# Attention block with layer norms and a token-shifted gated feed-forward network

A Trainium2 kernel in raw Bass, and a series of changes to it. Each change is traced through the code, then its result is given.

The kernel walks `SLOTS` slots, one for each pair of heads in each batch, and every engine runs its own stream, all but the sync engine over `kt` from 0 to 7. While slot `s.i` multiplies scores and weighted values on PE, the engines also prepare the next slot's q and k, normalise a token tile for the next batch (`pre`), and finish tiles of earlier batches (`post`, `tail`). Operands are split into a high and a low part: ACT writes the highs of q and k, Pool subtracts to get their lows, and the sync engine moves halves between partitions with `move_q` and `move_k`. Semaphores order all engines; `AHEAD` gives some of them a starting count, and helpers such as `lo_at` and `post_at` turn a slot or tile and a step into a count.

## The inputs

The reference program's inputs, by name, type and shape:

~~~text
L0_attn_x: float32 [8, 1024, 256]
L0_attn_q_w: float32 [16, 64, 256]
L0_attn_q_b: float32 [16, 1, 64]
L0_attn_k_w: float32 [16, 64, 256]
L0_attn_k_b: float32 [16, 1, 64]
L0_attn_v_w: float32 [16, 64, 256]
L0_attn_v_b: float32 [16, 1, 64]
L0_attn_l_w: float32 [256, 1024]
L0_attn_l_b: float32 [1, 256]
L0_ffn_W_r: float32 [256, 256]
L0_ffn_W_k: float32 [256, 256]
L0_ffn_W_v: float32 [256, 256]
L0_ffn_mu_r: float32 [256]
L0_ffn_mu_k: float32 [256]
~~~

## The kernel

This version passes the check below. Parts that the changes do not touch are left out, as marked.

~~~python
from contextlib import ExitStack
import concourse.bass as bass
from concourse import mybir
F32 = mybir.dt.float32
F32R = mybir.dt.float32r
ALU = mybir.AluOpType
ACT = mybir.ActivationFunctionType
AX = mybir.AxisListType
P = 128
HALF = 512
EPS = 1e-5
def attention_ffn_block(nc, x, wqk, bqk, wv, vb, wl, lb, ffn, mu, out, v_scr, c_scr):
    tokens, D = x.shape
    PAIRS = wqk.shape[0] - 1
    HP = PAIRS * P
    Dh = P // 2
    S = 1024
    B = tokens // S
    KT = S // P
    DC = D // P
    SLOTS = B * PAIRS
    assert PAIRS == 8 and KT == 8 and DC == 2 and S == 2 * HALF and B >= 3
# ... lines 23 to 26 left out
    with ExitStack() as ctx:
        def sb(name, shape, dt=F32):
            return ctx.enter_context(nc.sbuf_tensor(name, shape, dt))
        def sem(name):
            return ctx.enter_context(nc.semaphore(name))
# ... lines 32 to 75 left out
        score = [ctx.enter_context(nc.psum_tensor(f"score{h}", [P, S], F32)) for h in range(2)]
        context = ctx.enter_context(nc.psum_tensor("context", [P, S], F32))
        side = [ctx.enter_context(nc.psum_tensor(f"side{j}", [P, HALF], F32)) for j in range(2)]
        def sems(names):
            return [sem(n) for n in names.split()]
# ... lines 81 to 85 left out
        first_moments, first_power, first_norm, first_t, first_high, first_low, first_v, first_out = sems(
            "first_moments first_power first_norm first_t first_high first_low first_v first_out")
        scores_done, context_done, xn_transposed, v_done, qk_done = sems(
            "scores_done context_done xn_transposed v_done qk_done")
        att_done, y_transposed, ffk_done, ffr_done, ffv_done = sems(
            "att_done y_transposed ffk_done ffr_done ffv_done")
        max_done, inv_done, in_step, c_hi_done, post_step, mix_step, tail_step = sems(
            "max_done inv_done in_step c_hi_done post_step mix_step tail_step")
        exp_done, f_done, hi_done, w_hi_done, xt_done, y_step, ff_step, c_out_done = sems(
            "exp_done f_done hi_done w_hi_done xt_done y_step ff_step c_out_done")
        v_scaled_done, lo_first, lo_done, w_lo_done, c_lo_done, ka_lo_done, mix_lo_done = sems(
            "v_scaled_done lo_first lo_done w_lo_done c_lo_done ka_lo_done mix_lo_done")
        rstd_in, rstd_att, rstd_x1, rstd_ff = sems("rstd_in rstd_att rstd_x1 rstd_ff")
        x_in_dma, w_raw_dma, x_res_dma, c_in_dma, v_pair_dma, v_out_dma, q_dma = sems(
# ... lines 100 to 102 left out
        IN = "stats mean norm high low v0 v1".split()
        POST = "bias stats mean norm x1 x1_stats x1_mean y".split()
        MIX = "diff mix high".split()
        TAIL = "square high gate product stats mean norm out".split()
        FF = "relu exp sum".split()
        AHEAD = {
            "pe": ((context_done, 2), (xn_transposed, 1), (v_done, 2), (qk_done, 4), (att_done, 1),
                   (y_transposed, 1), (ffr_done, 1), (ffv_done, 1)),
            "dve": ((in_step, len(IN)), (post_step, len(POST)), (mix_step, len(MIX)), (tail_step, 2 * len(TAIL))),
            "act": ((exp_done, 2), (xt_done, 1), (c_out_done, 1)),
            "pool": ((v_scaled_done, 8), (lo_done, 2), (w_lo_done, 1), (c_lo_done, 1), (ka_lo_done, 1)),
            "sp": ((v_out_dma, 16), (q_dma, 32), (c_out_dma, 16), (out_dma, 16)),
        }
        sp_passed, pool_passed, act_passed, dve_passed = sems("sp_passed pool_passed act_passed dve_passed")
        def exp_at(i, kt, h):
            return i * 16 + (kt * 2 + h + 3)
        def context_at(i, kt):
            return i * 8 + (kt + 3)
        def in_at(i, step):
            return i * len(IN) + (IN.index(step) + 1 + len(IN))
        def post_at(n, step):
            return n * len(POST) + (POST.index(step) + 1 + len(POST))
        def mix_at(n, step):
            return n * len(MIX) + (MIX.index(step) + 1 + len(MIX))
        def tail_at(n, step):
            return n * len(TAIL) + (TAIL.index(step) + 1 + 2 * len(TAIL))
        def ff_at(n, step):
            return n * len(FF) + (FF.index(step) + 1)
        def y_at(n, step):
            return n * 2 + step
        QK = (("k", 0), ("q", 0), ("q", 1), ("k", 1))
        def f_at(n, u):
            return n * 4 + (u + 1)
        def hi_at(n, u):
            return n * 4 + (u + 1)
        def lo_at(n, u):
            return n * 4 + (u + 3)
        def qk_at(n, u):
            return n * 4 + (u + 5)
        def v_at(i, c):
            return i * 2 + (c + 3)
        class Slot:
            def __init__(self, i, b, p, par, qk=True, pre=True, post=True, tail=True, more=True):
                self.i, self.b, self.p, self.par, self.more = i, b, p, par, more
                self.qk, self.pre, self.post, self.tail = qk, pre, post, tail
        def walk(fori, first_tiles, slot, last_slot):
            first_tiles()
            with fori(0, 4) as q:
                for par in range(2):
                    slot(Slot(q * 2 + par, 0, q * 2 + par, par, post=False, tail=False))
            slot(Slot(8, 1, 0, 0, tail=False))
            slot(Slot(9, 1, 1, 1))
            with fori(0, 3) as q:
# ... lines 156 to 165 left out
            slot(Slot(first + 6, B - 1, 6, 0, pre=False))
            slot(Slot(first + 7, B - 1, 7, 1, pre=False, qk=False, more=False))
            last_slot(first, first - 1, None, 1)
            with fori(0, 3) as q:
# ... lines 170 to 173 left out
            last_slot(None, None, SLOTS - 1, 0)
        def halves(c):
            return slice(c * HALF, (c + 1) * HALF)
        def head_rows(h):
            return slice(h * Dh, (h + 1) * Dh)
        raw = e_ring[:, :, :].rearrange("p a c -> p (a c)")
        raw_wl = raw[:, 0:2 * S].rearrange("p (g d) -> p g d", d=D)
        raw_ffn = raw[:, 2 * S:2 * S + 3 * DC * D].rearrange("p (w c) -> p w c", w=3)
        raw_x = raw[:, 2 * S:4 * S].rearrange("p (t d) -> p t d", d=D)
        def first_tile(t):
            return raw_x[:, t, :]
        def first_bank(t, c):
            return side[1 - c][:, :] if t % 2 else context[:, halves(c)]
        SIDE0, SIDE1, LAST_K, LAST_R, LAST_Y = range(5)
        banks = [side[0][:, :], side[1][:, :], context[:, 0:HALF], context[:, HALF:S], score[0][:, 0:HALF]]
        OUT_PARTS = ((0, 2), (2, 5), (5, 8))
        block = ctx.enter_context(nc.Block())
        @block.sync
        def _(sp):
            for s, n in AHEAD["sp"]:
                sp.sem_inc(s, n)
            for g in range(2):
                sp.dma_start(first_tile(slice(4 * g, 4 * g + 4)),
                             x_tiles[4 * g:4 * g + 4].rearrange("n p d -> p n d")).then_inc(first_x_dma[g], 16)
            sp.dma_start(e_ring[:, 0:2, :], wv).then_inc(wv_dma, 16)
            sp.dma_start(v_bias[:, :], vb.partition_broadcast(P)).then_inc(bias_dma, 16)
            sp.dma_start(qk_bias[:, :, :], bqk).then_inc(bias_dma, 16)
            sp.dma_start(l_bias[:, :], lb.partition_broadcast(P)).then_inc(bias_dma, 16)
            sp.dma_start(mu_sb[:, :, :], mu).then_inc(bias_dma, 16)
            def load_x(i):
                sp.wait_ge(xn_transposed, i + 1)
                sp.sem_inc(sp_passed, 1)
                sp.dma_start(x_n[:, :], x_tiles[i + 8]).then_inc(x_in_dma, 16)
            def load_w(n, pair):
                sp.wait_ge(w_lo_done, n + 1)
                sp.sem_inc(sp_passed, 1)
                sp.dma_start(w_raw[:, :, :], wqk[pair]).then_inc(w_raw_dma, 16)
            def store_v(i, b, t):
                sp.wait_ge(in_step, in_at(i, "v1"))
                sp.sem_inc(sp_passed, 1)
                sp.dma_start(v_scr[b, :, :, t, :].rearrange("g p c -> p g c"),
                             v_out[:, :].rearrange("p (g c) -> p g c", c=P)).then_inc(v_out_dma, 16)
            def load_v(i, par):
                sp.wait_ge(v_scaled_done, i * 8)
                sp.sem_inc(sp_passed, 1)
                sp.dma_start(v_pair[:, par, :, :], v_scr_slots[i]).then_inc(v_pair_dma, 16)
            def move_q(n, par):
                sp.wait_ge(lo_done, lo_at(n, 2))
                sp.sem_inc(sp_passed, 1)
                sp.dma_start(q_st[Dh:P, par, 0, :].bitcast(F32), q_lo[0:Dh, :].bitcast(F32)).then_inc(q_dma, 16)
                sp.dma_start(q_st[0:Dh, par, 1, :].bitcast(F32), q_lo[Dh:P, :].bitcast(F32)).then_inc(q_dma, 16)
            def move_k(n, par, c):
                sp.wait_ge(lo_done, lo_at(n, QK.index(("k", c))))
                sp.sem_inc(sp_passed, 1)
                for dst, src in ((k_st, k_sw), (k_sw, k_st)):
                    sp.dma_start(dst[Dh:P, par, 0, halves(c)].bitcast(F32),
                                 src[0:Dh, par, 0, halves(c)].bitcast(F32)).then_inc(k_dma[c], 16)
                    sp.dma_start(dst[0:Dh, par, 1, halves(c)].bitcast(F32),
                                 src[Dh:P, par, 1, halves(c)].bitcast(F32)).then_inc(k_dma[c], 16)
            def load_post(n, par, stored):
                sp.wait_ge(c_lo_done, n + 1)
                sp.sem_inc(sp_passed, 1)
                sp.wait_ge(c_out_dma, stored)
                sp.sem_inc(sp_passed, 1)
                sp.dma_start(c_in[:, :, :], c_scr_tiles[n]).then_inc(c_in_dma, 16)
                sp.wait_ge(tail_step, tail_at(n - 2, "out"))
                sp.sem_inc(sp_passed, 1)
                sp.dma_start(x1[:, par, :], x_tiles[n]).then_inc(x_res_dma, 16)
            def first_tiles():
                load_w(0, 0)
                sp.wait_ge(wv_split, 1)
                sp.dma_start(e_ring[:, 0:2, :], wl).then_inc(wl_dma, 16)
                for t in range(KT):
                    sp.wait_ge(first_out, 2 * t + 2)
                    sp.dma_start(v_scr[0, :, :, t, :].rearrange("g p c -> p g c"),
                                 (v_out, c_out)[t % 2][:, :].rearrange("p (g c) -> p g c", c=P)
                                 ).then_inc(first_v_dma[t % 2], 16)
                sp.wait_ge(first_t, KT)
                sp.dma_start(raw_ffn, ffn).then_inc(ffn_dma, 16)
                for d in first_v_dma:
                    sp.wait_ge(d, 16 * KT // 2)
                load_v(0, 0)
                move_k(0, 0, 0)
                move_q(0, 0)
            def slot(s):
                if s.pre:
                    load_x(s.i)
                if s.qk:
                    load_w(s.i + 1, s.p + 1)
                if s.post:
                    load_post(s.i - 8, s.par, s.b * 128 + 16)
                move_k(s.i, s.par, 1)
                if s.pre:
                    store_v(s.i, s.b + 1, s.p)
                    sp.wait_ge(v_out_dma, s.i * 16 + 32)
                    sp.sem_inc(sp_passed, 1)
                if s.more:
                    load_v(s.i + 1, 1 - s.par)
                if s.qk:
                    move_k(s.i + 1, 1 - s.par, 0)
                    move_q(s.i + 1, 1 - s.par)
            def last_slot(n, a, o, par):
                if n is not None:
                    load_post(n, 1 - par, 16 * SLOTS + 16)
            walk(sp.Fori, first_tiles, slot, last_slot)
            sp.wait_ge(out_dma, 16 * (SLOTS + 1))
            sp.wait_ge(v_out_dma, 16 * (SLOTS - 7))
            sp.wait_ge(c_out_dma, 16 * (SLOTS + 1))
        @block.gpsimd
        def _(pool):
            for s, n in AHEAD["pool"]:
                pool.sem_inc(s, n)
            pool.memset(neg_half[:, :], -0.5)
# ... lines 287 to 293 left out
            pool.wait_ge(pool_ready, 2)
            def low(out, full, high):
                return pool.tensor_tensor(out, full, high.bitcast(F32), ALU.subtract)
            def power(row, sem_, at, done, n):
                pool.wait_ge(sem_, at)
                pool.sem_inc(pool_passed, 1)
                pool.tensor_tensor(var_eps[:, row:row + 1], mean_var[:, row, 1:2], eps[:, :], ALU.add).then_inc(done, 1)
                pool.wait_ge(done, n * 2 + 1)
                pool.sem_inc(pool_passed, 1)
                pool.tensor_tensor(rstd[:, row:row + 1], var_eps[:, row:row + 1], neg_half[:, :],
                                   ALU.pow).then_inc(done, 1)
            def split_w(n):
                pool.wait_ge(w_hi_done, n + 1)
                pool.sem_inc(pool_passed, 1)
                pool.wait_ge(qk_done, qk_at(n - 1, 3))
                pool.sem_inc(pool_passed, 1)
                low(w_lo[:, :, :], w_raw[:, :, :], w_hi[:, :, :]).then_inc(w_lo_done, 1)
            def split_qk(n, par, u):
                pool.wait_ge(hi_done, hi_at(n, u))
                pool.sem_inc(pool_passed, 1)
                kind, c = QK[u]
                if u == 1:
                    pool.wait_ge(q_dma, n * 32 + 32)
                    pool.sem_inc(pool_passed, 1)
                for h, done in enumerate((lo_first, lo_done)):
                    rows = head_rows(h)
                    if kind == "q":
                        low(q_lo[rows, halves(c)], qk_f[rows, u % 2, :],
                            q_st[rows, par, h, halves(c)]).then_inc(done, 1)
                    else:
                        low(k_sw[rows, par, h, halves(c)], qk_f[rows, u % 2, :],
                            k_st[rows, par, h, halves(c)]).then_inc(done, 1)
                    pool.wait_ge(done, n * 4 + (u + 1) if h == 0 else lo_at(n, u))
                    pool.sem_inc(pool_passed, 1)
            def scale_v(s, kt):
                pool.wait_ge(inv_done, s.i * 8 + (kt + 1))
                pool.sem_inc(pool_passed, 1)
                if kt == 0:
                    pool.wait_ge(v_pair_dma, s.i * 16 + 16)
                    pool.sem_inc(pool_passed, 1)
                pool.tensor_tensor(v_scaled[:, kt % 2, :].rearrange("p (h c) -> p h c", h=2),
                                   v_pair[:, s.par, kt, :].rearrange("p (h c) -> p h c", h=2),
                                   e_inv[:, kt % 2, :].unsqueeze(2).broadcast_to([P, 2, Dh]),
                                   ALU.mult).then_inc(v_scaled_done, 1)
            def split_context(n):
                pool.wait_ge(c_hi_done, n + 1)
                pool.sem_inc(pool_passed, 1)
                pool.wait_ge(att_done, n + 1)
                pool.sem_inc(pool_passed, 1)
                low(c_lo[:, :, :], c_in[:, :, :], c_hi[:, :, :]).then_inc(c_lo_done, 1)
            def split_ka(n):
                pool.wait_ge(tail_step, tail_at(n, "high"))
                pool.sem_inc(pool_passed, 1)
                low(ka_lo[:, :, :], k_sq[:, :, :], ka_hi[:, :, :]).then_inc(ka_lo_done, 1)
            def split_mix(n):
                pool.wait_ge(mix_step, mix_at(n, "high"))
                pool.sem_inc(pool_passed, 1)
                low(mix_lo[:, :, :, :], mix[:, :, :, :], mix_hi[:, :, :, :]).then_inc(mix_lo_done, 1)
            def first_tiles():
                for g in range(2):
                    tiles = slice(4 * g, 4 * g + 4)
                    pool.wait_ge(first_moments, 4 * g + 4)
                    pool.tensor_tensor(first_eps[:, tiles].unsqueeze(2), first_mean[:, tiles, 1:2],
# ... lines 357 to 364 left out
            def power_in(i):
                power(LN_IN, in_step, in_at(i, "mean"), rstd_in, i)
            def power_att(n):
                power(LN_ATT, post_step, post_at(n, "mean"), rstd_att, n)
            def power_x1(n):
                power(LN_X1, post_step, post_at(n, "x1_mean"), rstd_x1, n)
            def power_ff(n):
                power(LN_FF, tail_step, tail_at(n, "mean"), rstd_ff, n)
            def slot(s):
                n, o = s.i - 8, s.i - 9
                for kt in range(KT):
                    scale_v(s, kt)
                    if kt == 0 and s.tail:
                        power_att(o)
                    if kt == 0 and s.pre:
                        power_in(s.i)
                    if kt == 1 and s.tail:
                        power_x1(o)
                    if kt == 1:
                        split_qk(s.i, s.par, 3)
                    if kt == 2 and s.qk:
                        split_w(s.i + 1)
                    if kt == 2 and s.post:
                        split_context(n)
                    if kt == 3 and s.tail:
                        split_mix(o)
                    if kt == 5 and s.tail:
                        split_ka(o)
                    if 3 <= kt <= 5 and s.qk:
                        split_qk(s.i + 1, 1 - s.par, kt - 3)
                    if kt == 6 and s.tail:
                        power_ff(o)
            def last_slot(n, a, o, par):
                if a is not None:
                    power_att(a)
                if o is not None:
                    split_ka(o)
                if a is not None:
                    power_x1(a)
                if n is not None:
                    split_context(n)
                if o is not None:
                    power_ff(o)
                if a is not None:
                    split_mix(a)
            walk(pool.Fori, first_tiles, slot, last_slot)
        @block.scalar
        def _(act):
            for s, n in AHEAD["act"]:
                act.sem_inc(s, n)
            act.wait_ge(bias_dma, 64)
            act.activation(qk_bias[:, 0, :], qk_bias[:, 0, :], ACT.Copy, scale=Dh ** -0.5).then_inc(bias_ready, 1)
            act.wait_ge(bias_ready, 1)
            def high_w(n):
                act.wait_ge(w_raw_dma, n * 16 + 16)
                act.wait_ge(qk_done, qk_at(n - 1, 3))
                act.activation(w_hi[:, :, :], w_raw[:, :, :], ACT.Copy).then_inc(w_hi_done, 1)
            def keep_xt(i, buf, t):
                act.wait_ge(in_step, in_at(i, "low"))
                act.sem_inc(act_passed, 1)
                for dst, src in ((xt_hi, xn_hi), (xt_lo, xn_lo)):
                    last = act.activation(dst[:, buf, :, bass.ts(t, P)], src[:, :, :].bitcast(F32), ACT.Copy)
                last.then_inc(xt_done, 1)
            def full_qk(n, pair, u):
                act.wait_ge(qk_done, qk_at(n, u))
                act.wait_ge(lo_done, lo_at(n, u - 2))
                act.sem_inc(act_passed, 1)
                act.activation(qk_f[:, u % 2, :], side[1][:, :], ACT.Identity,
                               bias=qk_bias[:, "qk".index(QK[u][0]), bass.ds(pair, 1)],
                               scale=Dh ** -0.5 if QK[u][0] == "q" else 1.0).then_inc(f_done, 1)
            def high_qk(n, par, u):
                kind, c = QK[u]
                act.wait_ge(f_done, f_at(n, u))
                for h in range(2):
                    last = act.activation((q_st if kind == "q" else k_st)[head_rows(h), par, h, halves(c)],
                                          qk_f[head_rows(h), u % 2, :], ACT.Copy)
                last.then_inc(hi_done, 1)
            def exps(i, kt):
                for h in range(2):
                    act.wait_ge(max_done, i * 16 + (kt * 2 + h + 1))
                    act.wait_ge(context_done, i * 8 + (kt + 1))
                    act.activation(e_ring[:, (2 * kt + h) % 4, :], score[h][:, :], ACT.Exp,
                                   bias=neg_max[:, kt % 2, h:h + 1],
                                   accum_out=e_sum[:, kt % 2, h:h + 1]).then_inc(exp_done, 1)
            def ff_relu(n, bank):
                act.wait_ge(ffk_done, n + 1)
                act.wait_ge(ka_lo_done, n + 1)
                act.activation(k_sq[:, :, :], banks[bank][:, 0:D].rearrange("p (c t) -> p c t", c=DC),
                               ACT.Relu).then_inc(ff_step, 1)
            def ff_gate(n, bank):
                act.wait_ge(ffr_done, n + 2)
                act.wait_ge(tail_step, tail_at(n - 1, "product"))
                act.activation(gate[:, :], banks[bank][:, 0:D], ACT.Exp, scale=-1.0).then_inc(ff_step, 1)
                act.wait_ge(ff_step, ff_at(n, "exp"))
                act.activation(gate[:, :], gate[:, :], ACT.Copy, bias=1.0).then_inc(ff_step, 1)
            def keep_y(n, t, bank):
                act.wait_ge(mix_step, mix_at(n - 1, "mix"))
                act.sem_inc(act_passed, 1)
                act.activation(y_t[:, :, 0:1], y_t[:, :, P:P + 1], ACT.Copy,
                               scale=not_first[:, bass.ds(t, 1)]).then_inc(y_step, 1)
                act.wait_ge(y_transposed, n + 2)
                act.wait_ge(y_step, y_at(n, 1))
                act.activation(y_t[:, :, 1:P + 1], banks[bank][:, 0:D].rearrange("p (c t) -> p c t", c=DC),
                               ACT.Copy).then_inc(y_step, 1)
            def keep_context(i):
                act.wait_ge(context_done, context_at(i, 7))
                act.wait_ge(c_out_dma, i * 16 + 16)
                act.activation(c_out[:, :], context[:, :], ACT.Copy).then_inc(c_out_done, 1)
            def store_context(i, b, p):
                act.wait_ge(c_out_done, i + 2)
                act.dma_start(c_scr[b, :, :, p, :].rearrange("t r c -> r t c"),
                              c_out[:, :].rearrange("r (t c) -> r t c", c=P)).then_inc(c_out_dma, 16)
            def store_out(n):
                act.wait_ge(tail_step, tail_at(n, "out"))
                act.dma_start(out_tiles[n], ff[:, :]).then_inc(out_dma, 16)
            def first_tiles():
# ... lines 481 to 483 left out
                for t in range(KT):
                    act.wait_ge(first_t, t + 1)
                    act.activation(xt_hi[:, 0, :, bass.ts(t, P)],
                                   score[t % 2][:, 0:D].rearrange("p (c t) -> p c t", c=DC),
                                   ACT.Copy).then_inc(first_high, 1)
# ... lines 489 to 500 left out
            def slot(s):
                n, o = s.i - 8, s.i - 9
                for kt in range(KT):
                    if kt == 1:
                        full_qk(s.i, s.p, 3)
                        high_qk(s.i, s.par, 3)
                    if kt == 2 and s.tail:
                        keep_y(o, s.p, SIDE0)
                    if kt == 4 and s.tail:
                        ff_relu(o, SIDE0)
                    if kt == 5 and s.tail:
                        ff_gate(o, SIDE0)
                    if 3 <= kt <= 5 and s.qk:
                        full_qk(s.i + 1, s.p + 1, kt - 3)
                        high_qk(s.i + 1, 1 - s.par, kt - 3)
                    if kt < KT - 1:
                        exps(s.i, kt + 1)
                    elif s.more:
                        exps(s.i + 1, 0)
                    if kt == 1 and s.pre:
                        keep_xt(s.i, (s.b + 1) % 2, s.p)
                    if kt == 1 and s.qk:
                        high_w(s.i + 1)
                keep_context(s.i)
                store_context(s.i, s.b, s.p)
                if s.tail:
                    store_out(o)
            def last_slot(n, a, o, par):
                if o is not None:
                    ff_relu(o, LAST_K)
                    ff_gate(o, LAST_R)
                if a is not None:
                    keep_y(a, a - (SLOTS - 9), LAST_Y)
                if o is not None:
                    store_out(o)
            walk(act.Fori, first_tiles, slot, last_slot)
        @block.vector
        def _(dve):
# ... lines 539 to 541 left out
            def high(out, full):
                return dve.tensor_copy(out, full)
            def low(out, full, high_part):
                return dve.tensor_tensor(out, full, high_part.bitcast(F32), ALU.subtract)
            def moments(row, src, sem_, at_src, at_stats):
# ... lines 547 to 552 left out
            def normalise(out, src, row):
                return dve.tensor_scalar(out, src, mean_var[:, row, 0:1], rstd[:, row:row + 1],
                                         ALU.subtract, ALU.mult)
            def in_moments(i):
                dve.wait_ge(x_in_dma, i * 16 + 16)
                moments(LN_IN, x_n[:, :], in_step, None, in_at(i, "stats"))
            def in_norm(i):
                dve.wait_ge(rstd_in, i * 2 + 2)
                normalise(x_n[:, :], x_n[:, :], LN_IN).then_inc(in_step, 1)
            def in_split(i):
                dve.wait_ge(xn_transposed, i + 2)
                dve.wait_ge(v_done, v_at(i - 1, 1))
                dve.wait_ge(xt_done, i + 1)
                xn = side[0][:, 0:D].rearrange("p (c t) -> p c t", c=DC)
                high(xn_hi[:, :, :], xn).then_inc(in_step, 1)
                dve.wait_ge(in_step, in_at(i, "high"))
                low(xn_lo[:, :, :], xn, xn_hi[:, :, :]).then_inc(in_step, 1)
            def in_v(i, c):
                dve.wait_ge(v_done, v_at(i, c))
                if c == 0:
                    dve.wait_ge(v_out_dma, i * 16 + 16)
                dve.tensor_tensor(v_out[:, halves(c)], side[1 - c][:, :], v_bias[:, halves(c)],
                                  ALU.add).then_inc(in_step, 1)
# ... lines 576 to 580 left out
            def inverse(i, kt):
                dve.wait_ge(exp_done, exp_at(i, kt, 1))
                dve.reciprocal(e_inv[:, kt % 2, :], e_sum[:, kt % 2, :]).then_inc(inv_done, 1)
            def post_high_context(n):
                dve.wait_ge(c_in_dma, n * 16 + 16)
                dve.wait_ge(att_done, n + 1)
                high(c_hi[:, :, :], c_in[:, :, :]).then_inc(c_hi_done, 1)
# ... lines 588 to 592 left out
            def post_residual(n, par):
                dve.wait_ge(rstd_att, n * 2 + 2)
                normalise(att[:, :], att[:, :], LN_ATT).then_inc(post_step, 1)
                dve.wait_ge(x_res_dma, n * 16 + 16)
                dve.wait_ge(post_step, post_at(n, "norm"))
                dve.tensor_tensor(x1[:, par, :], att[:, :], x1[:, par, :], ALU.add).then_inc(post_step, 1)
                moments(LN_X1, x1[:, par, :], post_step, post_at(n, "x1"), post_at(n, "x1_stats"))
            def post_y(n, par):
                dve.wait_ge(rstd_x1, n * 2 + 2)
                normalise(att[:, :], x1[:, par, :], LN_X1).then_inc(post_step, 1)
            def post_mix(n):
                dve.wait_ge(y_step, y_at(n, 2))
                dve.wait_ge(ffr_done, n + 1)
                dve.tensor_tensor(mix[:, 1, :, :], y_t[:, :, 1:P + 1], y_t[:, :, 0:P],
                                  ALU.subtract).then_inc(mix_step, 1)
                dve.wait_ge(mix_step, mix_at(n, "diff"))
                for w in range(2):
                    for c in range(DC):
                        last = dve.scalar_tensor_tensor(mix[:, w, c, :], mix[:, 1, c, :], mu_sb[:, w, c:c + 1],
                                                        y_t[:, c, 0:P], ALU.mult, ALU.add)
                last.then_inc(mix_step, 1)
                dve.wait_ge(mix_step, mix_at(n, "mix"))
                high(mix_hi[:, :, :, :], mix[:, :, :, :]).then_inc(mix_step, 1)
# ... lines 616 to 621 left out
            def tail_gate(n):
                dve.wait_ge(ff_step, ff_at(n, "sum"))
                dve.reciprocal(gate[:, :], gate[:, :]).then_inc(tail_step, 1)
# ... lines 625 to 635 left out
            def first_tiles():
# ... lines 637 to 649 left out
                dve.wait_ge(wv_high, 1)
                low(wv_lo[:, :, :], e_ring[:, 0:2, :], wv_hi[:, :, :]).then_inc(wv_split, 1)
                dve.wait_ge(bias_dma, 64)
                def first_split(t):
                    dve.wait_ge(first_high, t + 1)
                    low(xt_lo[:, 0, :, bass.ts(t, P)], score[t % 2][:, 0:D].rearrange("p (c t) -> p c t", c=DC),
                        xt_hi[:, 0, :, bass.ts(t, P)]).then_inc(first_low, 1)
                first_split(0)
                for t in range(KT):
# ... lines 659 to 662 left out
                    for c in range(2):
                        dve.wait_ge(first_v, 2 * t + c + 1)
                        dve.tensor_tensor((v_out, c_out)[t % 2][:, halves(c)], first_bank(t, c),
                                          v_bias[:, halves(c)], ALU.add).then_inc(first_out, 1)
                dve.wait_ge(weights_high, 2)
                low(wl_lo[:, :, :], raw_wl, wl_hi[:, :, :])
                low(ffn_lo[:, :, :, :].rearrange("p w c d -> p w (c d)"), raw_ffn,
                    ffn_hi[:, :, :, :].rearrange("p w c d -> p w (c d)")).then_inc(weights_split, 1)
                maxima(0, 0)
            def slot(s):
                n, o = s.i - 8, s.i - 9
                for kt in range(KT):
                    inverse(s.i, kt)
                    if kt == 0 and s.tail:
                        post_attention(o)
                    if kt == 0 and s.pre:
                        in_moments(s.i)
                    if kt == 1 and s.pre:
                        in_split(s.i)
                    if kt == 2 and s.pre:
                        in_v(s.i, 0)
                    if kt == 2 and s.post:
                        post_high_context(n)
                    if kt == 3 and s.pre:
                        in_v(s.i, 1)
                    if kt == 6 and s.tail:
                        tail_product(o, SIDE1)
                    if kt == 7 and s.tail:
                        tail_out(o, 1 - s.par)
                    if kt < KT - 1:
                        maxima(s.i, kt + 1)
                    elif s.more:
                        maxima(s.i + 1, 0)
                    if kt == 0 and s.pre:
                        in_norm(s.i)
                    if kt == 0 and s.tail:
                        post_residual(o, 1 - s.par)
                    if kt == 1 and s.tail:
                        post_y(o, 1 - s.par)
                    if kt == 2 and s.tail:
                        post_mix(o)
                    if kt == 4 and s.tail:
                        tail_square(o)
                    if kt == 5 and s.tail:
                        tail_gate(o)
            def last_slot(n, a, o, par):
                if a is not None:
                    post_attention(a)
                if o is not None:
                    tail_square(o)
                if a is not None:
                    post_residual(a, par)
                if n is not None:
                    post_high_context(n)
                if o is not None:
                    tail_gate(o)
                if a is not None:
                    post_y(a, par)
                if o is not None:
                    tail_product(o, SIDE1)
                if a is not None:
                    post_mix(a)
                if o is not None:
                    tail_out(o, 1 - par)
            walk(dve.Fori, first_tiles, slot, last_slot)
        @block.tensor
        def _(pe):
# ... lines 730 to 732 left out
            def take(bank, *freed):
                for done, at in busy[bank]:
                    pe.wait_ge(done, at)
                busy[bank] = list(freed)
            def split_product(out, pairs, first=True, last=True):
                terms = [t for a_hi, a_lo, b_hi, b_lo in pairs
                         for t in ((a_hi, b_hi), (a_hi, b_lo), (a_lo, b_hi))]
                for k, (a, b) in enumerate(terms):
                    mm = pe.matmul(out, a, b, start=first and k == 0, stop=last and k == len(terms) - 1)
                return mm
            def transpose_xn(i):
                take(0, (in_step, in_at(i, "low")))
                pe.wait_ge(in_step, in_at(i, "norm"))
                for c in range(DC):
                    mm = pe.transpose(side[0][:, bass.ts(c, P)], x_n[:, bass.ts(c, P)], ident[:, :])
                mm.then_inc(xn_transposed, 1)
            def project_v(i, c):
                take(1 - c, (in_step, in_at(i, ("v0", "v1")[c])))
                pe.wait_ge(in_step, in_at(i, "low"))
                split_product(side[1 - c][:, :],
                              [(xn_hi[:, k, :], xn_lo[:, k, :], wv_hi[:, k, halves(c)], wv_lo[:, k, halves(c)])
                               for k in range(DC)]).then_inc(v_done, 1)
            def project_qk(n, u):
                take(1, (f_done, f_at(n, u)))
                if u == 0:
                    pe.wait_ge(w_lo_done, n + 2)
                    pe.wait_ge(xt_done, (n // 8) * 8 + 1)
                kind, half = QK[u]
                w = slice(0, P) if kind == "q" else slice(P, 2 * P)
                buf = (n // 8) % 2
                split_product(side[1][:, :],
                              [(w_hi[:, k, w], w_lo[:, k, w], xt_hi[:, buf, k, halves(half)],
                                xt_lo[:, buf, k, halves(half)]) for k in range(DC)]).then_inc(qk_done, 1)
            def scores(i, par, kt):
                if kt == 0:
                    pe.wait_ge(q_dma, i * 32 + 64)
                    pe.wait_ge(k_dma[0], i * 64 + 64)
                if kt == KT // 2:
                    pe.wait_ge(k_dma[1], i * 64 + 64)
                for h in range(2):
                    pe.wait_ge(exp_done, i * 16 + (kt * 2 + h + 1))
                    for c in range(2):
                        for k in (k_st, k_sw):
                            mm = pe.matmul(score[h][:, halves(c)], k[:, par, h, bass.ts(kt, P)],
                                           q_st[:, par, h, halves(c)], start=k is k_st, stop=k is k_sw)
                    mm.then_inc(scores_done, 1)
            def weighted(i, kt):
# ... lines 780 to 782 left out
                for c in range(2):
                    for h in range(2):
                        mm = pe.matmul(context[head_rows(h), halves(c)], v_scaled[:, kt % 2, head_rows(h)],
                                       e_ring[:, (2 * kt + h) % 4, halves(c)], start=kt == 0, stop=kt == KT - 1)
                mm.then_inc(context_done, 1)
            def project_out(n, part):
                if part == 0:
                    take(SIDE0, (post_step, post_at(n, "bias")))
                    pe.wait_ge(c_lo_done, n + 2)
                mm = split_product(side[0][:, 0:D],
                                   [(c_hi[:, g, :], c_lo[:, g, :], wl_hi[:, g, :], wl_lo[:, g, :])
                                    for g in range(*OUT_PARTS[part])], first=part == 0, last=part == 2)
                if part == 2:
                    mm.then_inc(att_done, 1)
            def transpose_y(n, bank):
                take(bank, (y_step, y_at(n, 2)))
                pe.wait_ge(post_step, post_at(n, "y"))
                for c in range(DC):
                    mm = pe.transpose(banks[bank][:, bass.ts(c, P)], att[:, bass.ts(c, P)], ident[:, :])
                mm.then_inc(y_transposed, 1)
            def feed_k(n, bank):
                take(bank, (ff_step, ff_at(n, "relu")))
                pe.wait_ge(mix_lo_done, n + 1)
                for d in range(DC):
                    mm = split_product(banks[bank][:, bass.ts(d, P)],
                                       [(ffn_hi[:, 1, c, bass.ts(d, P)], ffn_lo[:, 1, c, bass.ts(d, P)],
                                         mix_hi[:, 1, c, :], mix_lo[:, 1, c, :]) for c in range(DC)])
                mm.then_inc(ffk_done, 1)
# ... lines 811 to 849 left out
            def slot(s):
                n, o = s.i - 8, s.i - 9
                busy[SIDE0] = [(post_step, post_at(o, "bias")) if s.tail else (in_step, in_at(s.i - 1, "v1"))]
                busy[SIDE1] = [(tail_step, tail_at(o - 1, "product")), (f_done, f_at(s.i, 2))][not s.tail:]
                for kt in range(KT):
                    if kt < KT - 1:
                        scores(s.i, s.par, kt + 1)
                    elif s.more:
                        scores(s.i + 1, 1 - s.par, 0)
                    weighted(s.i, kt)
                    if kt == 0:
                        project_qk(s.i, 3)
                    if kt == 0 and s.pre:
                        transpose_xn(s.i)
                    if kt == 1 and s.pre:
                        project_v(s.i, 0)
                    if kt == 1 and s.tail:
                        transpose_y(o, SIDE0)
                    if kt == 2 and s.pre:
                        project_v(s.i, 1)
                    if 2 <= kt <= 4 and s.qk:
                        project_qk(s.i + 1, kt - 2)
                    if kt == 3 and s.tail:
                        feed_k(o, SIDE0)
                    if kt == 4 and s.tail:
                        feed_r(o, SIDE0)
                    if kt == 5 and s.tail:
                        feed_v(o, SIDE1)
                    if kt >= 5 and s.post:
                        project_out(n, kt - 5)
            def last_slot(n, a, o, par):
                if o is not None:
                    busy[SIDE1] = [(tail_step, tail_at(o - 1, "product"))]
                    busy[LAST_K] = [(ff_step, ff_at(o - 1, "relu")), (c_out_done, SLOTS + 1)]
                    busy[LAST_R] = [(ff_step, ff_at(o - 1, "exp")), (c_out_done, SLOTS + 1)]
                    feed_k(o, LAST_K)
                    feed_r(o, LAST_R)
                    feed_v(o, SIDE1)
                if a is not None:
                    busy[LAST_Y] = [(y_step, y_at(a - 1, 2)), (exp_done, exp_at(SLOTS - 1, KT - 1, 1))]
                    transpose_y(a, LAST_Y)
                if n is not None:
                    busy[SIDE0] = [(post_step, post_at(a, "bias"))]
                    for part in range(3):
                        project_out(n, part)
            walk(pe.Fori, first_tiles, slot, last_slot)
def kernel(**inputs):
# ... lines 897 to 901 left out
    B, S, D = x.shape
    H, Dh, _ = f["attn_q_w"].shape
    pairs, chunks = H * Dh // P, D // P
    def chunked(w):
        return w.T.reshape(chunks, P, -1).transpose(1, 0, 2)
    def by_pair(w):
        return chunked(w.reshape(H * Dh, D)).reshape(P, chunks, pairs, P).transpose(2, 0, 1, 3)
# ... lines 909 to 923 left out
    aps = {k: nc.dram_tensor(f"in_{k}", v.shape, F32, kind="ExternalInput").ap() for k, v in laid.items()}
    out = nc.dram_tensor("out", (B * S, D), F32, kind="ExternalOutput").ap()
    v_scr = nc.dram_tensor("v_scr", (B, pairs, P, S // P, P), F32, kind="Internal").ap()
    c_scr = nc.dram_tensor("c_scr", (B, S // P, P, pairs, P), F32, kind="Internal").ap()
# ... lines 928 to 931 left out
~~~

## The check

Each version is built for the chip and then run in the instruction-level simulator with its race detector on. The run must end, and the outputs must be finite and agree with the reference within bounds. A version can fail by a data race (a PSUM bank conflict among them), a semaphore race, a deadlock, NaN or inf, wrong values, a read of memory that it has not written, or a refusal by the build. The simulator fills memory that was never written with NaN and refuses most reads of bytes that still belong to an earlier tile.

## Change 1, to the kernel above

~~~diff
--- before.py
+++ after.py
@@ -130,7 +130,6 @@
             return n * len(FF) + (FF.index(step) + 1)
         def y_at(n, step):
             return n * 2 + step
-        QK = (("k", 0), ("q", 0), ("q", 1), ("k", 1))
         def f_at(n, u):
             return n * 4 + (u + 1)
         def hi_at(n, u):
@@ -223,7 +222,7 @@
                 sp.dma_start(q_st[Dh:P, par, 0, :].bitcast(F32), q_lo[0:Dh, :].bitcast(F32)).then_inc(q_dma, 16)
                 sp.dma_start(q_st[0:Dh, par, 1, :].bitcast(F32), q_lo[Dh:P, :].bitcast(F32)).then_inc(q_dma, 16)
             def move_k(n, par, c):
-                sp.wait_ge(lo_done, lo_at(n, QK.index(("k", c))))
+                sp.wait_ge(lo_done, lo_at(n, 2 + c))
                 sp.sem_inc(sp_passed, 1)
                 for dst, src in ((k_st, k_sw), (k_sw, k_st)):
                     sp.dma_start(dst[Dh:P, par, 0, halves(c)].bitcast(F32),
@@ -253,8 +252,8 @@
                 for d in first_v_dma:
                     sp.wait_ge(d, 16 * KT // 2)
                 load_v(0, 0)
+                move_q(0, 0)
                 move_k(0, 0, 0)
-                move_q(0, 0)
             def slot(s):
                 if s.pre:
                     load_x(s.i)
@@ -270,8 +269,8 @@
                 if s.more:
                     load_v(s.i + 1, 1 - s.par)
                 if s.qk:
+                    move_q(s.i + 1, 1 - s.par)
                     move_k(s.i + 1, 1 - s.par, 0)
-                    move_q(s.i + 1, 1 - s.par)
             def last_slot(n, a, o, par):
                 if n is not None:
                     load_post(n, 1 - par, 16 * SLOTS + 16)
@@ -311,18 +310,17 @@
             def split_qk(n, par, u):
                 pool.wait_ge(hi_done, hi_at(n, u))
                 pool.sem_inc(pool_passed, 1)
-                kind, c = QK[u]
-                if u == 1:
+                if u == 0:
                     pool.wait_ge(q_dma, n * 32 + 32)
                     pool.sem_inc(pool_passed, 1)
                 for h, done in enumerate((lo_first, lo_done)):
                     rows = head_rows(h)
-                    if kind == "q":
-                        low(q_lo[rows, halves(c)], qk_f[rows, u % 2, :],
-                            q_st[rows, par, h, halves(c)]).then_inc(done, 1)
+                    if u < 2:
+                        low(q_lo[rows, halves(u)], qk_f[rows, u, :],
+                            q_st[rows, par, h, halves(u)]).then_inc(done, 1)
                     else:
-                        low(k_sw[rows, par, h, halves(c)], qk_f[rows, u % 2, :],
-                            k_st[rows, par, h, halves(c)]).then_inc(done, 1)
+                        low(k_sw[rows, par, h, halves(u - 2)], qk_f[rows, u - 2, :],
+                            k_st[rows, par, h, halves(u - 2)]).then_inc(done, 1)
                     pool.wait_ge(done, n * 4 + (u + 1) if h == 0 else lo_at(n, u))
                     pool.sem_inc(pool_passed, 1)
             def scale_v(s, kt):
@@ -378,11 +376,11 @@
                         power_att(o)
                     if kt == 0 and s.pre:
                         power_in(s.i)
-                    if kt == 1 and s.tail:
+                    if kt == 0 and s.tail:
                         power_x1(o)
                     if kt == 1:
                         split_qk(s.i, s.par, 3)
-                    if kt == 2 and s.qk:
+                    if kt == 1 and s.qk:
                         split_w(s.i + 1)
                     if kt == 2 and s.post:
                         split_context(n)
@@ -430,13 +428,12 @@
                 act.wait_ge(lo_done, lo_at(n, u - 2))
                 act.sem_inc(act_passed, 1)
                 act.activation(qk_f[:, u % 2, :], side[1][:, :], ACT.Identity,
-                               bias=qk_bias[:, "qk".index(QK[u][0]), bass.ds(pair, 1)],
-                               scale=Dh ** -0.5 if QK[u][0] == "q" else 1.0).then_inc(f_done, 1)
+                               bias=qk_bias[:, u // 2, bass.ds(pair, 1)],
+                               scale=Dh ** -0.5 if u < 2 else 1.0).then_inc(f_done, 1)
             def high_qk(n, par, u):
-                kind, c = QK[u]
                 act.wait_ge(f_done, f_at(n, u))
                 for h in range(2):
-                    last = act.activation((q_st if kind == "q" else k_st)[head_rows(h), par, h, halves(c)],
+                    last = act.activation((q_st, k_st)[u // 2][head_rows(h), par, h, halves(u % 2)],
                                           qk_f[head_rows(h), u % 2, :], ACT.Copy)
                 last.then_inc(hi_done, 1)
             def exps(i, kt):
@@ -679,6 +676,8 @@
                         in_moments(s.i)
                     if kt == 1 and s.pre:
                         in_split(s.i)
+                    if kt == 1 and s.tail:
+                        post_y(o, 1 - s.par)
                     if kt == 2 and s.pre:
                         in_v(s.i, 0)
                     if kt == 2 and s.post:
@@ -697,8 +696,6 @@
                         in_norm(s.i)
                     if kt == 0 and s.tail:
                         post_residual(o, 1 - s.par)
-                    if kt == 1 and s.tail:
-                        post_y(o, 1 - s.par)
                     if kt == 2 and s.tail:
                         post_mix(o)
                     if kt == 4 and s.tail:
@@ -757,12 +754,11 @@
                 if u == 0:
                     pe.wait_ge(w_lo_done, n + 2)
                     pe.wait_ge(xt_done, (n // 8) * 8 + 1)
-                kind, half = QK[u]
-                w = slice(0, P) if kind == "q" else slice(P, 2 * P)
+                w = slice((u // 2) * P, (u // 2) * P + P)
                 buf = (n // 8) % 2
                 split_product(side[1][:, :],
-                              [(w_hi[:, k, w], w_lo[:, k, w], xt_hi[:, buf, k, halves(half)],
-                                xt_lo[:, buf, k, halves(half)]) for k in range(DC)]).then_inc(qk_done, 1)
+                              [(w_hi[:, k, w], w_lo[:, k, w], xt_hi[:, buf, k, halves(u % 2)],
+                                xt_lo[:, buf, k, halves(u % 2)]) for k in range(DC)]).then_inc(qk_done, 1)
             def scores(i, par, kt):
                 if kt == 0:
                     pe.wait_ge(q_dma, i * 32 + 64)
~~~

The change reorders the projection units from k, q, q, k to q, q, k, k, issues `move_q` before `move_k`, and moves `power_x1`, `split_w` and `post_y` earlier. Two things are to be checked: whether every producer and wait on `lo_done` and `q_dma` agrees on what unit `u` holds, and whether `split_w` at `kt == 1` waits on nothing that depends on later Pool work.

`lo_done` starts at 2 and gains 1 per unit, so `lo_at(n, u)` = 4n + u + 3 means units 0 to u are split. `project_qk` takes weight columns from `(u // 2) * P`, `full_qk` bias row `u // 2`, `high_qk` `(q_st, k_st)[u // 2]`, and `split_qk` writes `q_lo` for `u < 2`. All four say q, q, k, k. `move_q` and `move_k(n, par, 0)` wait for units 0 to 2, `move_k(n, par, 1)` for unit 3. `q_lo` is first rewritten at unit 0, where `n * 32 + 32` counts 32 ahead plus two DMAs of 16 per earlier slot.

`split_w(s.i + 1)` needs `qk_at(s.i, 3)`, made on PE at `kt == 0`, and `high_w`, which follows `exps(s.i, 2)` and `keep_xt(s.i)` on ACT. The exponentials need `context_done` at `s.i * 8 + 3`, thus `scale_v(s, 0)`, and `maxima(s.i, 2)` behind `post_y`, thus `power_x1`. `keep_xt` follows `in_split`, thus `power_in`. Pool issues these at `kt == 0`. `power_x1` waits for `post_residual`, whose Pool inputs `power_att` and `power_in` stand before it, so no circle closes.

Verdict: it passes the check.

Result: the version passed the check.

## Change 2, on top of change 1

~~~diff
--- before.py
+++ after.py
@@ -217,7 +217,7 @@
                 sp.sem_inc(sp_passed, 1)
                 sp.dma_start(v_pair[:, par, :, :], v_scr_slots[i]).then_inc(v_pair_dma, 16)
             def move_q(n, par):
-                sp.wait_ge(lo_done, lo_at(n, 2))
+                sp.wait_ge(lo_done, lo_at(n, 1))
                 sp.sem_inc(sp_passed, 1)
                 sp.dma_start(q_st[Dh:P, par, 0, :].bitcast(F32), q_lo[0:Dh, :].bitcast(F32)).then_inc(q_dma, 16)
                 sp.dma_start(q_st[0:Dh, par, 1, :].bitcast(F32), q_lo[Dh:P, :].bitcast(F32)).then_inc(q_dma, 16)
~~~

The change makes `move_q` wait for `lo_done` to reach `lo_at(n, 1)` instead of `lo_at(n, 2)` before it issues its two DMAs. Two things are to be checked: whether both column halves of `q_lo`, for both heads, are written at that count, and whether `scores` has by then finished reading the rows of `q_st[:, par]` that the DMAs overwrite.

In the version it starts from, units 0 and 1 are the two column halves of q. `lo_done` begins at 2, so `lo_at(n, 1)` = 4n + 4 stands for both units of slot n. `split_qk` raises `lo_done` only for head 1, but it first waits for `lo_first` at `n * 4 + (u + 1)`, raised by head 0. At the new count all four pieces of `q_lo` are written; at unit 2 `split_qk` writes only `k_sw`. The next rewrite of `q_lo`, at unit 0 of slot n + 1, still waits for both DMAs through `q_dma`.

The last readers of `q_st[:, par]` are the `scores` matmuls of slot n - 2. PE issues the last of them two slots ahead of n, at `kt == 6`, and `project_qk(n, 1)` in the slot before n, at `kt == 3`. The Trainium skill's page "TensorE: Matmul & The Clock Gate" states that matmuls complete in program order. From `qk_done` the chain runs through `full_qk`, `f_done`, `high_qk`, `hi_done` and `split_qk` to `lo_done`, so those reads have ended when `move_q` passes.

Verdict: it passes the check.

Result: the version passed the check.

## Change 3, to the kernel above

~~~diff
--- before.py
+++ after.py
@@ -223,7 +223,7 @@
                 sp.dma_start(q_st[Dh:P, par, 0, :].bitcast(F32), q_lo[0:Dh, :].bitcast(F32)).then_inc(q_dma, 16)
                 sp.dma_start(q_st[0:Dh, par, 1, :].bitcast(F32), q_lo[Dh:P, :].bitcast(F32)).then_inc(q_dma, 16)
             def move_k(n, par, c):
-                sp.wait_ge(lo_done, lo_at(n, QK.index(("k", c))))
+                sp.wait_ge(lo_done, lo_at(n, 2 + c))
                 sp.sem_inc(sp_passed, 1)
                 for dst, src in ((k_st, k_sw), (k_sw, k_st)):
                     sp.dma_start(dst[Dh:P, par, 0, halves(c)].bitcast(F32),
@@ -253,8 +253,8 @@
                 for d in first_v_dma:
                     sp.wait_ge(d, 16 * KT // 2)
                 load_v(0, 0)
+                move_q(0, 0)
                 move_k(0, 0, 0)
-                move_q(0, 0)
             def slot(s):
                 if s.pre:
                     load_x(s.i)
~~~

The change makes `move_k` wait for `lo_at(n, 2 + c)`, and issues `move_q` before `move_k` in the sync engine's `first_tiles`, with `QK` kept. Two things are to be checked: whether `lo_done` at that count covers the `k_st` and `k_sw` half that `move_k` copies, and whether no step needed to reach that count waits on a DMA queued behind it.

`QK` puts the first k half at unit 0 and the second at unit 3. `lo_done` starts at 2, so `lo_at(n, 2)` = 4n + 5 means units 0, 1 and 2 are split. For `c` = 0 that includes unit 0, whose `k_st` highs precede `hi_done` and whose `k_sw` lows precede `lo_done`. For `c` = 1 the count is `lo_at(n, 3)`, exactly unit 3. Both copies find their sources complete.

Units 0 to 2 of slot n need `hi_done`, and unit 1 also needs `q_dma` at `n * 32 + 32`: the 32 ahead plus the moves of earlier slots, issued earlier on the sync queue. In the printed lines only `scores` waits on `k_dma`. `scores(n, par, 0)` also waits for `q_dma` at `n * 32 + 64`, which `move_q(n, par)` supplies after `lo_at(n, 2)`, so no step towards that count can stand behind it. PE issues `project_qk(s.i + 1, 2)` at `kt == 4` and those scores at `kt == 7`. The `k_dma[1]` needed by `scores(s.i, s.par, 4)` comes from `move_k(s.i, s.par, 1)`, earlier in the queue. In `first_tiles` both moves now wait for the same count, 5.

Verdict: it passes the check.

Result: the version passed the check.

## Change 4, to the kernel above

~~~diff
--- before.py
+++ after.py
@@ -311,18 +311,17 @@
             def split_qk(n, par, u):
                 pool.wait_ge(hi_done, hi_at(n, u))
                 pool.sem_inc(pool_passed, 1)
-                kind, c = QK[u]
-                if u == 1:
+                if u == 0:
                     pool.wait_ge(q_dma, n * 32 + 32)
                     pool.sem_inc(pool_passed, 1)
                 for h, done in enumerate((lo_first, lo_done)):
                     rows = head_rows(h)
-                    if kind == "q":
-                        low(q_lo[rows, halves(c)], qk_f[rows, u % 2, :],
-                            q_st[rows, par, h, halves(c)]).then_inc(done, 1)
+                    if u < 2:
+                        low(q_lo[rows, halves(u)], qk_f[rows, u, :],
+                            q_st[rows, par, h, halves(u)]).then_inc(done, 1)
                     else:
-                        low(k_sw[rows, par, h, halves(c)], qk_f[rows, u % 2, :],
-                            k_st[rows, par, h, halves(c)]).then_inc(done, 1)
+                        low(k_sw[rows, par, h, halves(u - 2)], qk_f[rows, u - 2, :],
+                            k_st[rows, par, h, halves(u - 2)]).then_inc(done, 1)
                     pool.wait_ge(done, n * 4 + (u + 1) if h == 0 else lo_at(n, u))
                     pool.sem_inc(pool_passed, 1)
             def scale_v(s, kt):
~~~

The change makes `split_qk` treat units 0 and 1 as q and units 2 and 3 as k, and moves its `q_dma` wait to unit 0. Two things are to be checked: whether the unit in `qk_f` is of the kind that `full_qk` and `high_qk` produced under `QK`, and whether `k_sw` and `q_lo` hold their low parts when `move_k` and `move_q` pass `lo_done`.

`QK` still lists k, q, q, k for `project_qk`, `full_qk` and `high_qk`. At unit 0 of slot 0, `qk_f[:, 0, :]` therefore holds the first k half, and `high_qk(0, 0, 0)` writes `k_st` before it raises `hi_done` to 1. `split_qk` now takes `u < 2` as q and subtracts `q_st[rows, par, h, halves(u)]`. The printed writers of `q_st` are `high_qk` and `move_q`. The first write of these rows belongs to unit 1, behind the increment that releases Pool, and `move_q` waits for three splits. Pool's own waits are `hi_at(0, 0)` = 1 and `q_dma` at 32, which `AHEAD` supplies. Nothing holds the subtraction back, so it reads `q_st` before anything has written it.

The counts break as well. `move_k(0, 0, 0)` waits for `lo_at(0, QK.index(("k", 0)))` = 3, one split, but `k_sw` half 0 is now written at unit 2, and the copy would take unwritten lows. At `move_q`'s count of 5, `q_lo` is filled with differences of mismatched parts. Both copies come after the first split, so the read of `q_st` is met first.

Verdict: it reads memory that it has not written, or goes out of bounds.

Result: the version read memory that it had not written, or went out of bounds.

~~~text
RuntimeError: Attempt to read data for sbuf tensor q_st (id: 14) accessed memory that's uninitialized
~~~
